# A change to a kernel

A Trainium2 kernel in raw Bass. Each change is traced through the code before it is run; then its result is given, and at the end why.

## The inputs

The reference program's inputs, by name, type and shape:

~~~text
x: float32 [8, 256, 256]
ctx_768: float32 [8, 256, 192]
mask_BxS2_bk0: bool [8, 256]
L0_attn_wq: float32 [16, 256, 16]
L0_attn_bq: float32 [16, 1, 16]
L0_attn_wk: float32 [16, 256, 16]
L0_attn_bk: float32 [16, 1, 16]
L0_attn_wv: float32 [16, 256, 16]
L0_attn_bv: float32 [16, 1, 16]
L0_attn_wo: float32 [256, 256]
L0_attn_bo: float32 [256]
L0_xattn_Wq: float32 [256, 256]
L0_xattn_bq: float32 [256]
L0_xattn_Wk: float32 [192, 256]
L0_xattn_bk: float32 [256]
L0_xattn_Wv: float32 [192, 256]
L0_xattn_bv: float32 [256]
L0_ffn_gate_w: float32 [256, 8]
L0_ffn_Wg: float32 [8, 256, 512]
L0_ffn_Wu: float32 [8, 256, 512]
L0_ffn_Wd: float32 [8, 512, 256]
L1_attn_Wq: float32 [256, 256]
L1_attn_bq: float32 [256]
L1_attn_Wk: float32 [256, 256]
L1_attn_bk: float32 [256]
L1_attn_Wv: float32 [256, 256]
L1_attn_bv: float32 [256]
L1_attn_Wo: float32 [256, 256]
L1_attn_bo: float32 [256]
L1_xattn_ln_x_g: float32 [192]
L1_xattn_ln_x_b: float32 [192]
L1_xattn_ln_l_g: float32 [256]
L1_xattn_ln_l_b: float32 [256]
L1_xattn_qn_g: float32 [64]
L1_xattn_kn_g: float32 [64]
L1_xattn_Wq: float32 [256, 256]
L1_xattn_Wkv: float32 [512, 192]
L1_xattn_Wlkv: float32 [512, 256]
L1_xattn_Wo: float32 [256, 256]
L1_xattn_bo: float32 [256]
L1_ffn_Wr: float32 [256, 8]
L1_ffn_W1: float32 [8, 256, 1024]
L1_ffn_b1: float32 [8, 1024]
L1_ffn_W2: float32 [8, 1024, 256]
L1_ffn_b2: float32 [8, 256]
L2_attn_w_qkv: float32 [256, 768]
L2_attn_w_out: float32 [256, 256]
L2_xattn_Wq: float32 [256, 512]
L2_xattn_Wk: float32 [192, 512]
L2_xattn_Wv: float32 [192, 512]
L2_xattn_Wo: float32 [512, 256]
L2_xattn_bo: float32 [256]
L2_ffn_Ws1: float32 [256, 128]
L2_ffn_Ws2: float32 [128, 256]
L2_ffn_W1: float32 [8, 256, 128]
L2_ffn_W2: float32 [8, 128, 256]
L2_ffn_Wr: float32 [256, 8]
L3_attn_Wq: float32 [256, 1024]
L3_attn_Wk: float32 [256, 1024]
L3_attn_Wv: float32 [256, 1024]
L3_attn_Wo: float32 [1024, 256]
L3_attn_rel_emb: float32 [32, 16]
L3_xattn_Wq: float32 [256, 1024]
L3_xattn_Wk: float32 [192, 1024]
L3_xattn_Wv: float32 [192, 1024]
L3_xattn_Wo: float32 [1024, 256]
L3_xattn_bo: float32 [256]
L3_ffn_shared_w1: float32 [1024, 256]
L3_ffn_shared_w2: float32 [256, 1024]
L3_ffn_experts_w1: float32 [8, 1024, 256]
L3_ffn_experts_w2: float32 [8, 256, 1024]
L3_ffn_gate_w: float32 [8, 256]
~~~

## The kernel

This version passes the check below. Parts that the changes do not touch are left out, as marked.

~~~python
import numpy as np
import concourse.bass as bass
from concourse import mybir
from contextlib import ExitStack
F32 = mybir.dt.float32
F32R = mybir.dt.float32r
BF16 = mybir.dt.bfloat16
U32 = mybir.dt.uint32
U8 = mybir.dt.uint8
ALU = mybir.AluOpType
ACT = mybir.ActivationFunctionType
AX = mybir.AxisListType
ds = bass.ds
P = 128
B, S, D, C = 8, 256, 256, 192
T = B * S
NT = T // P
# ... lines 18 to 42 left out
        self.sem = sem
        self.base = 0
# ... lines 45 to 48 left out
        self.filled, self.freed = filled, freed
        self.per = [0] * 8
        self.where = {}
    def add(self, key, bank):
        self.per[bank] += 1
        self.where[key] = (bank, self.per[bank])
    def bank(self, key):
        return self.where[key][0]
# ... lines 57 to 59 left out
    def done(self, key, i):
        b, n = self.where[key]
        return self.filled[b].at(i, self.per[b], n)
# ... lines 63 to 71 left out
        self.nc, self.dram, self.count = nc, dram, 0
        def sb(name, cols, dt=F32, rows=P):
            return ctx.enter_context(nc.sbuf_tensor(name, [rows, cols], dt))
        def sig(name):
            return Signal(ctx.enter_context(nc.semaphore(name)))
        self.X = sb("X", NT * D)
# ... lines 78 to 89 left out
        self.vare = sb("vare", 64)
        self.rstd = sb("rstd", 64)
        self.mhalf = sb("mhalf", 64)
# ... lines 93 to 105 left out
        self.filled = [sig(f"bank{b}_filled") for b in range(8)]
        self.freed = [sig(f"bank{b}_freed") for b in range(8)]
# ... lines 108 to 120 left out
        self.var_ready = sig("var_ready")
        self.rstd_ready = sig("rstd_ready")
# ... lines 123 to 131 left out
        self.order = ORDER
        self.loaded[0].target, self.loaded[1].target = {}, {}
        self.out_stored = sig("out_stored")
# ... lines 135 to 142 left out
        self.places_ready = sig("places_ready")
        self.slots_ready = sig("slots_ready")
# ... lines 145 to 147 left out
        self.block_stored = [sig("block0_stored"), sig("block1_stored")]
        self.gathered = [sig(f"gathered{k}") for k in range(8)]
        self.xb_high = sig("block_high")
        self.added = sig("choices_added")
# ... lines 152 to 154 left out
        self.up_high, self.up_low = sig("up_high"), sig("up_low")
        self.down_high, self.down_low = sig("down_high"), sig("down_low")
# ... lines 157 to 171 left out
        self.second = [sig("second_max_ready"), sig("second_dve_step"), sig("second_x_final")]
# ... lines 173 to 177 left out
        self.x_done = sig("rows_normalized")
# ... lines 179 to 183 left out
        def sb(name, cols, dt=F32R):
            self.count += 1
            return scope.enter_context(self.nc.sbuf_tensor(f"{name}_{self.count}", [P, cols], dt))
# ... lines 187 to 191 left out
        self.nc, self.dram, self.X, self.W, self.bcast, self.cols = \
# ... lines 193 to 195 left out
        self.rowinv, self.mhalf, self.gates, self.top, self.topi, self.g1 = \
# ... lines 197 to 199 left out
        self.filled, self.freed, self.loaded, self.half_loaded, self.start_loaded, self.bias_loaded = \
# ... lines 201 to 205 left out
        self.scaled, self.pooled, self.norm_ready, self.order, self.out_stored, self.max_moved = \
# ... lines 207 to 209 left out
        self.rows_stored, self.places_ready, self.slots_ready, self.chosen_ready, self.sort_step, self.block_loaded = \
            g.rows_stored, g.places_ready, g.slots_ready, g.chosen_ready, g.sort_step, g.block_loaded
        self.block_stored, self.gathered, self.xb_high, self.added, self.finished, self.up_loaded = \
            g.block_stored, g.gathered, g.xb_high, g.added, g.finished, g.up_loaded
        self.down_loaded, self.up_high, self.up_low, self.down_high, self.down_low, self.mask_ready = \
# ... lines 215 to 222 left out
        self.var_ready, self.rstd_ready, self.inv_ready = g.second_norm
        self.stats, self.meanvar = g.stats[:, 48:96], g.meanvar[:, 16:32]
        self.vare, self.rstd, self.idle = g.vare[:, 32:48], g.rstd[:, 32:48], g.second_idle
        self.count = g.count + 1000
# ... lines 227 to 245 left out
    at, out = 0, {}
# ... lines 247 to 250 left out
def normalize_part1(nc, g, dve, x_at, tiles, t0, step, val, ready=None):
    for t in range(tiles):
        last = nc.vector.bn_stats(g.stats[:, (t0 + t) * 6:(t0 + t) * 6 + 6], x_at(t))
    step(last)
    nc.vector.tensor_copy(g.idle[:, :], g.mhalf[:, 0:1])
    for t in range(tiles):
        last = nc.vector.bn_aggr(g.meanvar[:, (t0 + t) * 2:(t0 + t) * 2 + 2], g.stats[:, (t0 + t) * 6:(t0 + t) * 6 + 6])
    step(last)
    mv = g.meanvar[:, t0 * 2:(t0 + tiles) * 2].rearrange("p (t two) -> p t two", two=2)
    nc.vector.tensor_scalar(g.vare[:, t0:t0 + tiles], mv[:, :, 1], LN_EPS, None, ALU.add)\
        .then_inc((ready or g.var_ready).sem, 1)
def normalize_part2(nc, g, x_at, tiles, t0, out_at=None):
    for t in range(tiles):
        last = nc.vector.tensor_scalar((out_at or x_at)(t), x_at(t), g.meanvar[:, (t0 + t) * 2:(t0 + t) * 2 + 1],
                                       g.rstd[:, t0 + t:t0 + t + 1], ALU.subtract, ALU.mult)
    return last
# ... lines 267 to 269 left out
    def add(self, key, bank):
        self.shared.add((self.tag, key), bank)
    def bank(self, key):
        return self.shared.bank((self.tag, key))
    def before(self, key, i):
        return self.shared.before((self.tag, key), i)
    def done(self, key, i):
        return self.shared.done((self.tag, key), i)
# ... lines 278 to 286 left out
    for part in parts:
        for _ in part:
# ... lines 289 to 311 left out
    order = []
# ... lines 313 to 318 left out
        def sb(name, cols, dt=F32, rows=P):
            g.count += 1
            return scope.enter_context(nc.sbuf_tensor(f"{name}_{g.count}", [rows, cols], dt))
# ... lines 322 to 349 left out
def attention_both(nc, g, name, n, scope, shared, x_ready=None):
    W, lay = g.W[n % 2], layout(name)
    m_ = Joint(nc, g, scope, W)
# ... lines 353 to 357 left out
    raw = [Wf[:, lay_f[f"half{k}"][0]:lay_f[f"half{k}"][0] + 4096] for k in range(2)]
    means = g.small[:, 64:80].rearrange("p (k b) -> p k b", b=B)
    def w(part, k, c0, c1, rows=P):
        first, count = lay[part]
# ... lines 362 to 368 left out
        ring = [0]
# ... lines 370 to 399 left out
    def bank(key):
        return g.psum[u.bank(key)]
    def filled(eng, key):
        eng.wait_ge(g.filled[u.bank(key)].sem, u.done(key, 0))
    def freed(eng, key):
        eng.wait_ge(g.freed[u.bank(key)].sem, u.taken(key, 0))
# ... lines 406 to 416 left out
        for row in (0, 64):
# ... lines 418 to 432 left out
        def claim(key):
            pe.wait_ge(g.freed[u.bank(key)].sem, u.before(key, 0))
            return bank(key)
        def done(key, ins):
            ins.then_inc(g.filled[u.bank(key)].sem, 1)
# ... lines 438 to 556 left out
    def scalar(act):
        def copy(key, out, src, scale=1.0):
# ... lines 559 to 568 left out
        for s in range(FIRST, END):
# ... lines 570 to 586 left out
            if i == 1 and a is not None:
                for part, out, c0, rows in (("xT", m_.xT, 24, (P, P)), ("cT", m_.cT, 28, (P, C - P))):
                    filled(act, (part, a))
                    for k in range(2):
                        r = rows[k]
                        ins = nc.scalar.activation(out[:r, k * S:(k + 1) * S], bank((part, a))[:r, k * S:(k + 1) * S], ACT.Identity,
                                                   scale=m_.cols[:r, c0 + k:c0 + k + 1], bias=m_.cols[:r, c0 + 2 + k:c0 + 3 + k])
# ... lines 594 to 648 left out
    def vector(dve):
        chained = [0]
        def step(ins):
            chained[0] += 1
            ins.then_inc(g.dve_step.sem, 1)
            dve.wait_ge(g.dve_step.sem, g.dve_step.base + chained[0])
# ... lines 655 to 658 left out
        for s in range(FIRST, END):
# ... lines 660 to 688 left out
            if i == 0 and a is not None:
                if x_ready:
                    dve.wait_ge(x_ready.sem, x_ready.base + a + 1)
                for t, src in enumerate(tokens(a)):
                    last = nc.vector.bn_stats(g.stats[:, (4 + t) * 6:(5 + t) * 6], src)
# ... lines 694 to 696 left out
                for t in range(4):
                    last = nc.vector.bn_aggr(g.meanvar[:, (4 + t) * 2:(5 + t) * 2], g.stats[:, (4 + t) * 6:(5 + t) * 6])
# ... lines 699 to 750 left out
        for sig in (g.rms_var, g.rms_ready, g.in_var, g.in_rstd, g.in_normed, g.var_ready, g.rstd_ready, g.x_final, g.routed):
# ... lines 752 to 755 left out
        def sb(name, cols, dt=F32, rows=P):
            g.count += 1
            return scope.enter_context(nc.sbuf_tensor(f"{name}_{g.count}", [rows, cols], dt))
# ... lines 759 to 782 left out
def attention64(nc, g, name, n, scope):
# ... lines 784 to 787 left out
    scale = 1.0 if c.get("noscale") else 0.125
    W, lay = g.W[n % 2], layout(name)
    raw = {part: W[:, lay[part][0]:lay[part][0] + 2 * inner] for part in "qkv"}
    m_ = Wide(nc, g, scope, inner, ctx, t5, raw, g.W[(n + 1) % 2])
# ... lines 792 to 826 left out
    ring = [0]
# ... lines 828 to 843 left out
        t, _, _ = quad(s, T_AT)
# ... lines 845 to 858 left out
    def bank(key):
        return g.psum[u.bank(key)]
    def filled(eng, key):
        eng.wait_ge(g.filled[u.bank(key)].sem, u.done(key, 0))
    def freed(eng, key):
        eng.wait_ge(g.freed[u.bank(key)].sem, u.taken(key, 0))
# ... lines 865 to 871 left out
    with nc.Block() as block:
# ... lines 873 to 900 left out
        def _(pe):
            def claim(key):
                pe.wait_ge(g.freed[u.bank(key)].sem, u.before(key, 0))
                return bank(key)
            def done(key, ins):
                ins.then_inc(g.filled[u.bank(key)].sem, 1)
# ... lines 907 to 916 left out
            def split(part, j):
                pe.wait_ge(g.w_split.sem, g.w_split.base + pieces.index((part, j)) + 1)
# ... lines 919 to 937 left out
            for s in range(STEPS):
# ... lines 939 to 962 left out
                y, yb, yi = quad(s, Y_AT)
# ... lines 964 to 1089 left out
        def _(pool):
# ... lines 1091 to 1094 left out
            def low(part, j):
# ... lines 1096 to 1101 left out
            def power(b):
                pool.wait_ge(g.var_ready.sem, g.var_ready.base + b + 1)
                nc.gpsimd.tensor_tensor(g.rstd[:, 0:2], g.vare[:, 0:2], g.mhalf[:, 0:2], ALU.pow).then_inc(g.rstd_ready.sem, 1)
# ... lines 1105 to 1141 left out
            def step(ins):
                chained[0] += 1
                ins.then_inc(g.dve_step.sem, 1)
                dve.wait_ge(g.dve_step.sem, g.dve_step.base + chained[0])
# ... lines 1146 to 1254 left out
        for half in g.ctx_half:
# ... lines 1256 to 1264 left out
    for sig in (g.max_ready, g.inv_ready, g.prob_scaled):
        sig.base += 4 * LAST
    for sig in (g.w_high, g.w_split):
# ... lines 1268 to 1278 left out
        def sb(name, cols, dt=F32):
            g.count += 1
            return scope.enter_context(nc.sbuf_tensor(f"{name}_{g.count}", [P, cols], dt))
# ... lines 1282 to 1286 left out
        self.raw = W[:, 0:6 * D]
# ... lines 1288 to 1298 left out
class Small:
    def __init__(self, nc, g, scope, early, V, alibi, causal):
        def sb(name, cols, dt=F32, rows=P):
            g.count += 1
            return scope.enter_context(nc.sbuf_tensor(f"{name}_{g.count}", [rows, cols], dt))
        def brief(name, cols, dt=F32, rows=P):
            g.count += 1
            return early.enter_context(nc.sbuf_tensor(f"{name}_{g.count}", [rows, cols], dt))
# ... lines 1307 to 1323 left out
        self.packed, self.offset, self.unit = brief("packed", HB), brief("offsetcols", 4), brief("unitcol", 1)
# ... lines 1325 to 1329 left out
def attention16(nc, g, name, n, scope, shared, early=None, guest=None):
# ... lines 1331 to 1334 left out
    m_ = Small(nc, g, scope, early or scope,
               [W[:, 5120 + k * VC:5120 + (k + 1) * VC] for k in range(3)] + [g.W[(n + 1) % 2][:, 7 * VC:8 * VC] if guest else W[:, 3 * VC:4 * VC]],
               alibi, causal)
    m_.probT.append(W[:, 4096:5120])
    raw = {part: W[:, lay[part][0]:lay[part][0] + 1024].rearrange("p (g c) -> p g c", c=32)[:, :, 0:16] for part in "qk"}
    raw["v"] = W[:, lay["v"][0]:lay["v"][0] + 2 * D]
    def split(w_, part):
        at = "qkv".index(part) * 512
        to = w_[:, at:at + 512]
        return to if part == "v" else to.rearrange("p (g d) -> p g d", d=16)
    def selection(qk, hl, p):
        at = ((2 * qk + hl) * 2 + p) * P
# ... lines 1347 to 1350 left out
    N_AT, OX_AT, OT_AT, Y_AT, VALUES_AT = S_AT + 8, (26, 30), 32, 33, 7
# ... lines 1352 to 1376 left out
        ring = [0]
# ... lines 1378 to 1427 left out
    def bank(key):
        return g.psum[u.bank(key)]
    def filled(eng, key):
        eng.wait_ge(g.filled[u.bank(key)].sem, u.done(key, 0))
    def freed(eng, key):
        eng.wait_ge(g.freed[u.bank(key)].sem, u.taken(key, 0))
    def rows(h):
        return HB * (h % 2), HB * (h % 2) + HB
# ... lines 1436 to 1486 left out
        def claim(key):
            pe.wait_ge(g.freed[u.bank(key)].sem, u.before(key, 0))
            return bank(key)
        def done(key, ins):
            ins.then_inc(g.filled[u.bank(key)].sem, 1)
# ... lines 1492 to 1775 left out
        for part in "qkv":
# ... lines 1777 to 1842 left out
    def gpsimd(pool):
# ... lines 1844 to 1852 left out
        for qk in range(2):
            for at, hl in ((SLOT_H0, 0), (SLOT_H1Q, qk), (SLOT_LQ, 1 - qk)):
                first = (2 * qk + hl) * 2 * P
# ... lines 1856 to 1899 left out
    def vector(dve):
        chained = [0]
        def step(ins):
            chained[0] += 1
            ins.then_inc(g.dve_step.sem, 1)
            dve.wait_ge(g.dve_step.sem, g.dve_step.base + chained[0])
# ... lines 1906 to 1924 left out
        last = nc.vector.tensor_copy(g.idle[:, :], g.mhalf[:, 0:1])
        if causal:
            three = lambda t: t[:, :].rearrange("p (n c) -> p n c", c=P)[:, ::2, :]
            last = nc.vector.tensor_copy(three(m_.mask3), m_.hide[:, :].unsqueeze(1).to_broadcast([P, 2, P]))
        if alibi:
            dve.wait_ge(g.pool_step.sem, g.pool_step.base + POOL_STEPS)
            slots = m_.by_slot[:, :].bitcast(F32).rearrange("p (k g c) -> p k g c", k=2, c=HB)
# ... lines 1932 to 1939 left out
            last = nc.vector.tensor_tensor(at(1, POS_AT + 3), at(0, POS_AT).bitcast(F32), m_.slopes[:, :], ALU.subtract)
# ... lines 1941 to 2119 left out
    sig = g.loaded[n % 2]
    W = g.W[n % 2]
    count = 0
    for part, (first, cols) in lay.items():
# ... lines 2124 to 2128 left out
    sig.target[n] = sig.base
class Dense:
    def __init__(self, nc, g, scope):
        def sb(name, cols, dt=F32R):
            g.count += 1
            return scope.enter_context(nc.sbuf_tensor(f"{name}_{g.count}", [P, cols], dt))
        self.upH, self.upL = [sb("upH0", 2048), sb("upH1", 2048)], [sb("upL0", 2048), sb("upL1", 2048)]
        self.downH, self.downL = [sb("downH0", 1024), sb("downH1", 1024)], [sb("downL0", 1024), sb("downL1", 1024)]
        self.hH, self.hL = sb("hH", 2048), sb("hL", 2048)
# ... lines 2138 to 2140 left out
def experts_dense(nc, g, name, n, scope):
    m_ = Dense(nc, g, scope)
    W, lay = g.W[n % 2], layout(name)
    raw = [W[:, lay[f"half{k}"][0]:lay[f"half{k}"][0] + 3072] for k in range(2)]
# ... lines 2145 to 2168 left out
    def bank(key):
        return g.psum[u.bank(key)]
    def filled(eng, key):
        eng.wait_ge(g.filled[u.bank(key)].sem, u.done(key, 0))
    def freed(eng, key):
        eng.wait_ge(g.freed[u.bank(key)].sem, u.taken(key, 0))
    def split(eng, sig, e):
        eng.wait_ge(sig.sem, sig.base + e + 1)
# ... lines 2177 to 2181 left out
    with nc.Block() as block:
# ... lines 2183 to 2190 left out
            def claim(key):
                pe.wait_ge(g.freed[u.bank(key)].sem, u.before(key, 0))
                return bank(key)
            def done(key, ins):
                ins.then_inc(g.filled[u.bank(key)].sem, 1)
# ... lines 2196 to 2271 left out
        def _(act):
# ... lines 2273 to 2278 left out
            def down_high(e):
# ... lines 2280 to 2286 left out
                    nc.scalar.activation(g.xH[:, at], bank(("X", c, k))[:, :], ACT.Copy).then_inc(g.x_high.sem, 1)
# ... lines 2288 to 2330 left out
        def _(pool):
            def low(sig, high, out, src, h_, e):
# ... lines 2333 to 2365 left out
        def _(dve):
            chained = [0]
            def step(ins):
                chained[0] += 1
                ins.then_inc(g.dve_step.sem, 1)
                dve.wait_ge(g.dve_step.sem, g.dve_step.base + chained[0])
# ... lines 2372 to 2375 left out
                    nc.vector.tensor_tensor(g.xL[:, at], bank(("X", c, k))[:, :], g.xH[:, at].bitcast(F32), ALU.subtract)\
                        .then_inc(g.freed[u.bank(("X", c, k))].sem, 1)
# ... lines 2378 to 2408 left out
            def complete(c):
                for k in range(2):
                    freed(dve, ("y", NU - PAIRS + c, k))
                normalize_part1(nc, g, dve, x_at(c), 4, 4 * c, step, None)
# ... lines 2413 to 2441 left out
    for sig in (g.h_low, g.h_high):
# ... lines 2443 to 2453 left out
class Units:
    def __init__(self, nc, g, scope):
        def sb(name, cols, dt=F32R):
            g.count += 1
            return scope.enter_context(nc.sbuf_tensor(f"{name}_{g.count}", [P, cols], dt))
# ... lines 2459 to 2461 left out
def experts_by_batch(nc, g, name, n, scope):
# ... lines 2463 to 2475 left out
    ex, w1, w2 = (g.small[:, k * NT:k * NT + B] for k in range(3))
    high, low = (a[:, :].rearrange("p (k t) -> p k t", k=2) for a in (g.xH, g.xL))
    both = lambda a: a.rearrange("p (k t) -> p k t", k=2)
    piece = lambda a, q: a.rearrange("p (k c) -> p k c", k=2)[:, :, q * 256:(q + 1) * 256]
    def bank(key):
        return g.psum[u.bank(key)]
    def filled(eng, key):
        eng.wait_ge(g.filled[u.bank(key)].sem, u.done(key, 0))
# ... lines 2484 to 2486 left out
    def split(eng, sig, j):
        eng.wait_ge(sig.sem, sig.base + j + 1)
    with nc.Block() as block:
# ... lines 2490 to 2508 left out
            def claim(key):
                pe.wait_ge(g.freed[u.bank(key)].sem, u.before(key, 0))
                return bank(key)
            def done(key, ins):
                ins.then_inc(g.filled[u.bank(key)].sem, 1)
# ... lines 2514 to 2557 left out
        def _(act):
# ... lines 2559 to 2563 left out
            def down_high(j):
# ... lines 2565 to 2599 left out
        def _(pool):
            def power(b):
                pool.wait_ge(g.var_ready.sem, g.var_ready.base + b + 1)
                nc.gpsimd.tensor_tensor(g.rstd[:, 2 * b:2 * b + 2], g.vare[:, 2 * b:2 * b + 2], g.mhalf[:, 0:2], ALU.pow).then_inc(g.rstd_ready.sem, 1)
# ... lines 2604 to 2616 left out
        def _(dve):
            chained = [0]
            def step(ins):
                chained[0] += 1
                ins.then_inc(g.dve_step.sem, 1)
                dve.wait_ge(g.dve_step.sem, g.dve_step.base + chained[0])
# ... lines 2623 to 2643 left out
            for j in range(NU):
                b, k = divmod(j, 2)
                for f2 in range(4):
# ... lines 2647 to 2651 left out
                    nc.vector.tensor_copy(m_.hH[:, at], bank(key)[:, :]).then_inc(g.h_high.sem, 1)
# ... lines 2653 to 2655 left out
                if k == 0 and b:
                    dve.wait_ge(g.rstd_ready.sem, g.rstd_ready.base + b)
# ... lines 2658 to 2668 left out
            dve.wait_ge(g.rstd_ready.sem, g.rstd_ready.base + B)
# ... lines 2670 to 2687 left out
SLOTS = 23
TILES = 2 * SLOTS
class Sparse:
    def __init__(self, nc, g, scope, other, raw):
        def sb(name, cols, dt=F32R):
            g.count += 1
            return scope.enter_context(nc.sbuf_tensor(f"{name}_{g.count}", [P, cols], dt))
        self.upH, self.upL = [sb("upH0", 2048), sb("upH1", 2048)], [sb("upL0", 2048), sb("upL1", 2048)]
        self.downH, self.downL = [sb("downH0", 2048), sb("downH1", 2048)], [sb("downL0", 2048), sb("downL1", 2048)]
        self.hH, self.hL = sb("hH", 2048), sb("hL", 2048)
# ... lines 2698 to 2704 stand in the diff
            nonlocal at
            at += cols
            return other[:, at - cols:at]
        self.first, self.second, self.rank, self.tmp = small(NT * E), small(NT * E), small((NT + 1) * E), small(2 * NT * E)
# ... lines 2709 to 2712 left out
        self.highi, self.lowi = small(2 * NT).bitcast(U32), small(2 * NT).bitcast(U32)
        self.found, self.token = small(2 * TILES), small(TILES)
        self.at_tile = small(NT * TILES).bitcast(BF16)
        self.tile_row = other[:, 4096:4096 + 2 * NT * TILES].bitcast(BF16)
        self.at_slot = other[:, 6144:8192].bitcast(BF16)
# ... lines 2718 to 2723 stand in the diff
        self.expert = sb("blockexpert", SLOTS + 1, U32)
def experts_sparse(nc, g, name, n, scope):
    W, lay = g.W[n % 2], layout(name)
    raw = [W[:, lay[f"half{k}"][0]:lay[f"half{k}"][0] + 4096] for k in range(2)]
    gate = W[:, lay["gate"][0]:lay["gate"][0] + 2 * E]
    m_ = Sparse(nc, g, scope, g.W[(n + 1) % 2], raw)
# ... lines 2730 to 2736 stand in the diff
        return q if q < FRONT else q - SLOTS
    def weights_of(q):
        return 0 if q < FRONT else min(q - FRONT + 1, SLOTS + 1)
# ... lines 2740 to 2746 stand in the diff
    for c in range(PAIRS):
        for k in range(2):
# ... lines 2749 to 2751 left out
    for q in range(NQ):
# ... lines 2753 to 2756 left out
        if q == FRONT - 1:
            u.add("source", 7)
# ... lines 2759 to 2764 stand in the diff
        eng.wait_ge(g.filled[u.bank(key)].sem, u.done(key, 0))
    def freed(eng, key):
        eng.wait_ge(g.freed[u.bank(key)].sem, u.taken(key, 0))
    def split(eng, sig, w):
        eng.wait_ge(sig.sem, sig.base + w + 1)
    with nc.Block() as block:
        @block.sync
        def _(sp):
            def load_weights(w):
                if w <= SLOTS:
                    if w == 1:
                        sp.wait_ge(g.slots_ready.sem, g.slots_ready.base + 1)
# ... lines 2777 to 2780 left out
                if w >= 2:
                    split(sp, g.up_low, w - 2)
                sp.dma_start(raw[w % 2][:, 0:2048], src[:, 0:2048]).then_inc(g.up_loaded[w % 2].sem, 16)
# ... lines 2784 to 2806 stand in the diff
                pe.wait_ge(g.freed[u.bank(key)].sem, u.before(key, 0))
                return bank(key)
            def done(key, ins):
                ins.then_inc(g.filled[u.bank(key)].sem, 1)
# ... lines 2811 to 2827 left out
            def sources():
                pe.wait_ge(g.places_ready.sem, g.places_ready.base + 3)
# ... lines 2830 to 2853 left out
            for q in range(NQ):
# ... lines 2855 to 2877 left out
                if q + 1 < NQ and block_of(q + 1) is not None:
# ... lines 2879 to 2882 left out
                    for k in range(2):
                        for t in range(2):
# ... lines 2885 to 2890 stand in the diff
                        freed(pe, ("u", q, f // 2))
                    for t in range(2):
                        c0 = f * S + t * P
                        for at, (h_, w_) in enumerate(((m_.hH, m_.downH), (m_.hH, m_.downL), (m_.hL, m_.downH))):
                            mm = nc.tensor.matmul(to[:, t * D:(t + 1) * D], h_[:, c0:c0 + P], w_[w % 2][:, f * D:(f + 1) * D],
# ... lines 2896 to 2898 left out
        def _(act):
# ... lines 2900 to 2910 left out
            def down_high(w):
# ... lines 2912 to 2914 left out
                nc.scalar.activation(m_.downH[w % 2][:, :], raw[w % 2][:, 2048:4096], ACT.Copy).then_inc(g.down_high.sem, 1)
# ... lines 2916 to 2919 left out
            def hidden_high(q, f2):
                act.wait_ge(g.h_raw.sem, g.h_raw.base + 4 * q + f2 + 1)
                nc.scalar.activation(m_.hH[:, f2 * 512:(f2 + 1) * 512], bank(("u", q, f2))[:, :], ACT.Copy).then_inc(g.h_high.sem, 1)
            def finish(b):
# ... lines 2924 to 2928 left out
                act.wait_ge(g.rstd_ready.sem, g.rstd_ready.base + b + 1)
# ... lines 2930 to 2939 left out
            down_high(0)
# ... lines 2941 to 2943 left out
                    .then_inc(g.freed[u.bank(("lg", c))].sem, 1)
# ... lines 2945 to 2957 stand in the diff
                    hidden_high(q, 0)
# ... lines 2959 to 2965 left out
                for b in completed(late(q) - 1):
                    finish(b)
                if q + 1 < NQ and block_of(q + 1) is not None:
                    key, jj = ("xT", q + 1), block_of(q + 1)
                    filled(act, key)
# ... lines 2971 to 2977 stand in the diff
            nc.gpsimd.memset(m_.all[:, :], 1.0)
# ... lines 2979 to 2985 left out
            def low(w):
# ... lines 2987 to 2995 stand in the diff
                for t in range(2):
                    i = 2 * j + t
                    nc.gpsimd.indirect_dma_start(m_.xb[j % 2][:, t * D:(t + 1) * D], None, rows_x,
                                                 bass.IndirectOffsetOnAxis(ap=m_.source[:, i:i + 1], axis=0)).then_inc(g.block_loaded[j % 2].sem, 16)
            split(pool, g.up_high, 0)
            nc.gpsimd.tensor_tensor(m_.upL[0][:, :], raw[0][:, 0:2048], m_.upH[0][:, :].bitcast(F32), ALU.subtract).then_inc(g.up_low.sem, 1)
# ... lines 3002 to 3004 left out
            nc.gpsimd.tensor_tensor(m_.downL[0][:, :], raw[0][:, 2048:4096], m_.downH[0][:, :].bitcast(F32), ALU.subtract).then_inc(g.down_low.sem, 1)
            pool.wait_ge(g.rows_stored.sem, g.rows_stored.base + 16)
            pool.wait_ge(g.slots_ready.sem, g.slots_ready.base + 3)
            fetch(0)
# ... lines 3009 to 3033 stand in the diff
            def step(ins):
                chained[0] += 1
                ins.then_inc(g.dve_step.sem, 1)
                dve.wait_ge(g.dve_step.sem, g.dve_step.base + chained[0])
# ... lines 3038 to 3042 left out
            ex, w1, w2 = (g.small[:, k * NT:(k + 1) * NT] for k in (1, 2, 3))
            def choose():
                filled(dve, "tokens")
                step(nc.vector.tensor_copy(g.g1[:, 0:NT * E], bank("tokens")[:, 0:NT * E]))
                nc.vector.tensor_copy(g.idle[:, :], g.mhalf[:, 0:1]).then_inc(g.freed[u.bank("tokens")].sem, 1)
# ... lines 3048 to 3058 left out
                nc.vector.tensor_tensor(m_.chosen[:, 0:128], m_.first, m_.second, ALU.add).then_inc(g.chosen_ready.sem, 1)
            def place():
# ... lines 3061 to 3063 left out
                nc.vector.tensor_copy(g.idle[:, :], g.mhalf[:, 0:1]).then_inc(g.freed[u.bank("rank")].sem, 1)
# ... lines 3065 to 3072 left out
                nc.vector.tensor_copy(g.idle[:, :], g.mhalf[:, 0:1]).then_inc(g.freed[u.bank("count")].sem, 1)
# ... lines 3074 to 3078 left out
                nc.vector.tensor_copy(m_.expert[:, 0:SLOTS], m_.expf).then_inc(g.slots_ready.sem, 1)
# ... lines 3080 to 3085 left out
                nc.vector.tensor_copy(m_.slots[:, :], m_.slotf).then_inc(g.slots_ready.sem, 1)
            each = lambda a, c: a.rearrange("p (i c) -> p i c", c=c)
            def mark_tiles():
                dve.wait_ge(g.slots_ready.sem, g.slots_ready.base + 2)
                nc.vector.tensor_scalar(m_.highi, m_.slots[:, :], 7, None, ALU.logical_shift_right)
                step(nc.vector.tensor_scalar(m_.lowi, m_.slots[:, :], P - 1, None, ALU.bitwise_and))
                nc.vector.tensor_copy(m_.high, m_.highi)
                step(nc.vector.tensor_copy(m_.low, m_.lowi))
# ... lines 3094 to 3103 stand in the diff
            def find_tokens():
                filled(dve, "source")
# ... lines 3106 to 3113 stand in the diff
                step(nc.vector.tensor_tensor(w2, ex, w1, ALU.mult))
            for c in range(PAIRS):
# ... lines 3116 to 3120 left out
            nc.vector.tensor_scalar(m_.step256, g.iota[:, :], 256.0, None, ALU.mult)
            step(nc.vector.tensor_tensor(pair(m_.tri), g.iota[:, :].unsqueeze(2).to_broadcast([P, E, E]), iota2, ALU.is_gt))
# ... lines 3123 to 3141 stand in the diff
                if j is None:
                    b = batch_of(q)
                    ins = nc.vector.tensor_tensor(m_.R[:, 2 * b * D:2 * (b + 1) * D], bank(key)[:, :], g.X[:, 2 * b * D:2 * (b + 1) * D], ALU.add)
# ... lines 3145 to 3151 stand in the diff
                if q:
                    take_y(q - 1)
                if q == 1:
                    place()
# ... lines 3156 to 3159 left out
                for f2 in range(4):
                    key = ("u", q, f2)
                    at = slice(f2 * 512, (f2 + 1) * 512)
                    if late(q) < 0:
                        dve.wait_ge(g.h_raw.sem, g.h_raw.base + 4 * q + f2 + 1)
                        nc.vector.tensor_copy(m_.hH[:, at], bank(key)[:, :]).then_inc(g.h_high.sem, 1)
# ... lines 3166 to 3170 left out
                if q + 1 < NQ and block_of(q + 1) is not None:
                    key, jj = ("xT", q + 1), block_of(q + 1)
# ... lines 3173 to 3184 stand in the diff
    def __init__(self, nc, g, scope):
        def sb(name, cols, dt=F32R):
            g.count += 1
            return scope.enter_context(nc.sbuf_tensor(f"{name}_{g.count}", [P, cols], dt))
# ... lines 3189 to 3195 left out
def experts_masked(nc, g, name, n, scope):
# ... lines 3197 to 3224 left out
    def bank(key):
        return g.psum[u.bank(key)]
    def filled(eng, key):
        eng.wait_ge(g.filled[u.bank(key)].sem, u.done(key, 0))
    def freed(eng, key):
        eng.wait_ge(g.freed[u.bank(key)].sem, u.taken(key, 0))
    def split(eng, sig, e):
        eng.wait_ge(sig.sem, sig.base + order.index(e) + 1)
# ... lines 3233 to 3237 left out
    with nc.Block() as block:
# ... lines 3239 to 3243 left out
            def claim(key):
                pe.wait_ge(g.freed[u.bank(key)].sem, u.before(key, 0))
                return bank(key)
            def done(key, ins):
                ins.then_inc(g.filled[u.bank(key)].sem, 1)
# ... lines 3249 to 3363 left out
        def _(pool):
            def low(e):
# ... lines 3366 to 3378 left out
        def _(dve):
            chained = [0]
            def step(ins):
                chained[0] += 1
                ins.then_inc(g.dve_step.sem, 1)
                dve.wait_ge(g.dve_step.sem, g.dve_step.base + chained[0])
# ... lines 3385 to 3387 left out
            def low(i):
# ... lines 3389 to 3393 left out
            def complete(c):
                for k in range(2):
                    filled(dve, ("y", c, k))
                    xa = g.X[:, (4 * c + 2 * k) * D:(4 * c + 2 * k + 2) * D]
                    nc.vector.tensor_tensor(xa, bank(("y", c, k))[:, :], xa, ALU.add).then_inc(g.freed[u.bank(("y", c, k))].sem, 1)
                for k in range(2):
                    freed(dve, ("y", c, k))
                normalize_part1(nc, g, dve, x_at(c), 4, 4 * c, step, None)
# ... lines 3402 to 3419 left out
            nc.vector.tensor_copy(g.idle[:, :], g.mhalf[:, 0:1]).then_inc(g.freed[u.bank("tokens")].sem, 1)
# ... lines 3421 to 3448 left out
    g.var_ready.base += PAIRS
    g.rstd_ready.base += PAIRS
# ... lines 3451 to 3457 stand in the diff
        dram[f"L2_ffn.e{e}"] = dram["L2_ffn.experts"][e, :, :]
    with ExitStack() as ctx:
# ... lines 3460 to 3499 left out
        while n < len(order):
            with ExitStack() as scope:
# ... lines 3502 to 3506 left out
                elif order[n] == "L1_attn":
                    with ExitStack() as early:
                        first = narrow(n, scope, early)
                    second = attention_both(nc, Beside(g), order[n + 1], n + 1, scope, shared, g.x_final)
# ... lines 3511 to 3519 left out
def arrange(inp, order):
    a = {k: np.asarray(v) for k, v in inp.items()}
    out = {}
    def tiles(w, cols=None):
        rows = -(-w.shape[0] // P) * P
# ... lines 3525 to 3535 left out
    def rows(*vs):
        return np.ascontiguousarray(np.concatenate([np.broadcast_to(v.reshape(1, -1), (P, v.size)) for v in vs], 1))
# ... lines 3538 to 3641 left out
~~~

## The check

Each version is built for the chip and then run in the instruction-level simulator with its race detector on. The run must end, and the outputs must be finite and agree with the reference within bounds. A version can fail by a data race, a semaphore race, a deadlock, NaN or inf, wrong values, a read of memory that it has not written, or a refusal by the build. The simulator fills memory that was never written with NaN and refuses most reads of bytes that still belong to an earlier tile.

## Change 1, to the kernel above

~~~diff
--- before.py
+++ after.py
@@ -2698,7 +2698,7 @@
         self.R = other[:, 0:4096]
         self.xb = [other[:, 4096:4608], other[:, 4608:5120]]
         self.yb = [other[:, 5120:5632], other[:, 5632:6144]]
-        self.yg = [raw[i // 16][:, D * (i % 16):D * (i % 16 + 1)] for i in range(2 * NT)]
+        self.yg = [raw[b // 4][:, 4 * D * (b % 4):4 * D * (b % 4 + 1)] for b in range(B)]
         self.xbH, self.xbL = ([a.rearrange("p (k t) -> p k t", k=2)[:, :, i * S:(i + 1) * S] for i in range(2)] for a in (g.xH, g.xL))
         at = 2048
         def small(cols):
@@ -2718,6 +2718,8 @@
         self.logits = other[:E, 0:T]
         self.gateH, self.gateL = sb("gateH", 2 * E), sb("gateL", 2 * E)
         self.source = sb("slot_tokens", TILES, U32)
+        self.place = sb("slot_places", TILES, U32)
+        self.offset, self.choice = sb("row_offsets", 2 * NT, F32), sb("choice_tiles", 2 * NT, F32)
         self.chosen = sb("chosen", 136, BF16)
         self.below, self.all = sb("below", P, BF16), sb("allones", P, BF16)
         self.slots = sb("slots", 32, U32)
@@ -2730,7 +2732,7 @@
     FRONT = 4
     NQ = SLOTS + B
     SETS = SLOTS + 2 if FRONT < B else SLOTS + 1
-    rows_x, slots_y = g.dram["rows_x"], g.dram["slots_y"]
+    rows_x, rows_y = g.dram["rows_x"], g.dram["rows_y"]
     def block_of(q):
         return q - FRONT if FRONT <= q < FRONT + SLOTS else None
     def batch_of(q):
@@ -2740,7 +2742,10 @@
     def late(q):
         return q - FRONT - SLOTS
     def completed(l):
-        return range(2 * (l - 1), 2 * l) if 1 <= l < B - FRONT else range(0)
+        return range(max(2 * l - 1, 0), 2 * l + 1) if 0 <= l < B - FRONT else range(0)
+    def next_weights(q):
+        w = weights_of(q)
+        return w + 1 if last_unit(w) == q and w + 1 < SETS else None
     def last_unit(w):
         return FRONT - 1 if w == 0 else FRONT + w - 1 if w <= SLOTS else NQ - 1
     u = g.uses()
@@ -2759,6 +2764,7 @@
         if q + 1 < NQ and block_of(q + 1) is not None:
             u.add(("xT", q + 1), 6 + q % 2)
         u.add(("y", q), 4 + q % 2)
+    u.add("last", 4 + NQ % 2)
     def bank(key):
         return g.psum[u.bank(key)]
     def filled(eng, key):
@@ -2784,23 +2790,30 @@
                 if w >= 2:
                     split(sp, g.down_low, w - 2)
                 sp.dma_start(raw[w % 2][:, 2048:4096], src[:, 2048:4096]).then_inc(g.down_loaded[w % 2].sem, 16)
-            def store_block(j):
-                freed(sp, ("y", FRONT + j))
-                sp.dma_start(slots_y[j * S:(j + 1) * S, :].rearrange("(t p) d -> p t d", p=P), m_.yb[j % 2].rearrange("p (t d) -> p t d", d=D))\
-                    .then_inc(g.block_stored[j % 2].sem, 16)
+            def load_choices(b):
+                filled(sp, ("u", FRONT + SLOTS + b // 4, b % 4))
+                for k in range(2):
+                    sp.dma_start(m_.yg[b][:, 2 * k * D:2 * (k + 1) * D].rearrange("p (t d) -> p t d", d=D),
+                                 rows_y[k * T + b * S:k * T + (b + 1) * S, :].rearrange("(t p) d -> p t d", p=P)).then_inc(g.gathered[b].sem, 16)
             sp.dma_start(rows_x.rearrange("(t p) d -> p t d", p=P), g.X[:, :].rearrange("p (t d) -> p t d", d=D)).then_inc(g.rows_stored.sem, 16)
             for w in range(1, SETS):
                 load_weights(w)
-                if w >= 4:
-                    store_block(w - 4)
-            for j in range(SETS - 4, SLOTS):
-                store_block(j)
+            split(sp, g.up_low, SETS - 1)
+            split(sp, g.down_low, SETS - 1)
+            for parity in range(2):
+                sig = g.block_stored[parity]
+                sp.wait_ge(sig.sem, sig.base + 32 * ((SLOTS + 1 - parity) // 2))
+            for b in range(B):
+                load_choices(b)
             out = g.dram["out"]
-            for b in range(B):
+            for b in range(B - 1):
                 sp.wait_ge(g.finished.sem, g.finished.base + b + 1)
                 sp.dma_start(out[b * S:(b + 1) * S, :].rearrange("(t p) d -> p t d", p=P),
                              g.X[:, 2 * b * D:2 * (b + 1) * D].rearrange("p (t d) -> p t d", d=D)).then_inc(g.out_stored.sem, 16)
-            sp.wait_ge(g.out_stored.sem, 16 * B)
+            for t in (NT - 2, NT - 1):
+                sp.wait_ge(g.x_done.sem, g.x_done.base + t - NT + 3)
+                sp.dma_start(out[t * P:(t + 1) * P, :], g.X[:, t * D:(t + 1) * D]).then_inc(g.out_stored.sem, 16)
+            sp.wait_ge(g.out_stored.sem, 16 * (B + 1))
         @block.tensor
         def _(pe):
             def claim(key):
@@ -2885,6 +2898,18 @@
                             mm = nc.tensor.transpose(to[:, k * S + t * P:k * S + (t + 1) * P], m_.xb[jj % 2][:, t * D + k * P:t * D + (k + 1) * P], g.ident[:, :])
                     done(("xT", q + 1), mm)
                 split(pe, g.down_low, w)
+                if q == NQ - 1:
+                    for t, key in enumerate((("y", q), "last")):
+                        to = claim(key)
+                        for f in range(8):
+                            if t == 0 and f % 2 == 0:
+                                freed(pe, ("u", q, f // 2))
+                            c0 = f * S + t * P
+                            for at, (h_, w_) in enumerate(((m_.hH, m_.downH), (m_.hH, m_.downL), (m_.hL, m_.downH))):
+                                mm = nc.tensor.matmul(to[:, 0:D], h_[:, c0:c0 + P], w_[w % 2][:, f * D:(f + 1) * D],
+                                                      start=(f == 0 and at == 0), stop=(f == 7 and at == 2))
+                        done(key, mm)
+                    continue
                 to = claim(("y", q))
                 for f in range(8):
                     if f % 2 == 0:
@@ -2945,13 +2970,9 @@
             act.wait_ge(g.chosen_ready.sem, g.chosen_ready.base + 1)
             nc.scalar.activation(g.small[:, NT:2 * NT], g.small[:, NT:2 * NT], ACT.Exp).then_inc(g.act_step.sem, 1)
             for q in range(NQ):
-                after = weights_of(q) + 1 if last_unit(weights_of(q)) == q and weights_of(q) + 1 < SETS else None
+                after = next_weights(q)
                 hidden(q, 0)
                 hidden(q, 1)
-                if q == 2:
-                    act.wait_ge(g.places_ready.sem, g.places_ready.base + 1)
-                    nc.scalar.activation(m_.tile_row.rearrange("p (i c) -> p i c", c=2 * TILES)[:, :, 0:TILES],
-                                         m_.at_tile.rearrange("p (i c) -> p i c", c=TILES), ACT.Copy, scale=m_.row).then_inc(g.places_ready.sem, 1)
                 if after is not None:
                     up_high(after)
                 if late(q) >= 0:
@@ -2971,7 +2992,7 @@
                     nc.scalar.activation(m_.xbH[jj % 2], bank(key)[:, :].rearrange("p (k t) -> p k t", k=2), ACT.Copy).then_inc(g.xb_high.sem, 1)
                 if after is not None:
                     down_high(after)
-            for b in range(2 * (B - FRONT - 2), B):
+            for b in completed(B - FRONT - 1):
                 finish(b)
         @block.gpsimd
         def _(pool):
@@ -2987,9 +3008,18 @@
                 split(pool, g.up_high, w)
                 nc.gpsimd.tensor_tensor(m_.upL[w % 2][:, :], raw[w % 2][:, 0:2048], m_.upH[w % 2][:, :].bitcast(F32), ALU.subtract)\
                     .then_inc(g.up_low.sem, 1)
-                split(pool, g.down_high, w)
-                nc.gpsimd.tensor_tensor(m_.downL[w % 2][:, :], raw[w % 2][:, 2048:4096], m_.downH[w % 2][:, :].bitcast(F32), ALU.subtract)\
-                    .then_inc(g.down_low.sem, 1)
+            def scatter(j, t):
+                if t == 0:
+                    freed(pool, ("y", FRONT + j))
+                    if j:
+                        sig = g.block_stored[(j - 1) % 2]
+                        pool.wait_ge(sig.sem, sig.base + 32 * ((j + 1) // 2))
+                else:
+                    sig = g.block_stored[j % 2]
+                    pool.wait_ge(sig.sem, sig.base + 32 * (j // 2) + 16)
+                i = 2 * j + t
+                nc.gpsimd.indirect_dma_start(rows_y, bass.IndirectOffsetOnAxis(ap=m_.place[:, i:i + 1], axis=0),
+                                             m_.yb[j % 2][:, t * D:(t + 1) * D], None).then_inc(g.block_stored[j % 2].sem, 16)
             def fetch(j):
                 if j >= 2:
                     filled(pool, ("xT", FRONT + j - 2))
@@ -3009,25 +3039,20 @@
             fetch(1)
             for w in range(1, SETS):
                 low(w)
+                if w >= 3:
+                    scatter(w - 3, 1)
                 if w + 1 < SLOTS:
                     fetch(w + 1)
-            def power(b):
-                pool.wait_ge(g.var_ready.sem, g.var_ready.base + b + 1)
-                nc.gpsimd.tensor_tensor(g.rstd[:, 2 * b:2 * b + 2], g.vare[:, 2 * b:2 * b + 2], g.mhalf[:, 0:2], ALU.pow).then_inc(g.rstd_ready.sem, 1)
-            split(pool, g.up_low, SETS - 1)
-            split(pool, g.down_low, SETS - 1)
-            for parity in range(2):
-                sig = g.block_stored[parity]
-                pool.wait_ge(sig.sem, sig.base + 16 * ((SLOTS + 1 - parity) // 2))
-            for t in range(NT):
-                for k in range(2):
-                    nc.gpsimd.indirect_dma_start(m_.yg[2 * t + k], None, slots_y,
-                                                 bass.IndirectOffsetOnAxis(ap=m_.slots[:, k * NT + t:k * NT + t + 1], axis=0))\
-                        .then_inc(g.gathered[t // 2].sem, 16)
-                if t in (9, 11):
-                    power(t // 2 - 4)
-            for b in range(2, B):
-                power(b)
+                if w >= 2:
+                    scatter(w - 2, 0)
+            scatter(SLOTS - 1, 1)
+            def power(i, t0, tiles):
+                pool.wait_ge(g.var_ready.sem, g.var_ready.base + i + 1)
+                nc.gpsimd.tensor_tensor(g.rstd[:, t0:t0 + tiles], g.vare[:, t0:t0 + tiles], g.mhalf[:, 0:tiles], ALU.pow).then_inc(g.rstd_ready.sem, 1)
+            for b in range(B - 1):
+                power(b, 2 * b, 2)
+            power(B - 1, NT - 2, 1)
+            power(B, NT - 1, 1)
         @block.vector
         def _(dve):
             chained = [0]
@@ -3094,10 +3119,12 @@
                 nc.vector.tensor_tensor(each(m_.at_tile, TILES), m_.count[:, 0:TILES].unsqueeze(1).to_broadcast([P, 2 * NT, TILES]),
                                         m_.high.unsqueeze(2).to_broadcast([P, 2 * NT, TILES]), ALU.is_equal).then_inc(g.places_ready.sem, 1)
                 dve.wait_ge(g.places_ready.sem, g.places_ready.base + 1)
-                for k in range(2):
-                    half = slice(k * NT, (k + 1) * NT)
-                    nc.vector.tensor_tensor(each(m_.tile_row, 2 * TILES)[:, half, TILES:2 * TILES], each(m_.at_tile, TILES)[:, half, :],
-                                            m_.count[:, 0:NT].unsqueeze(2).to_broadcast([P, NT, TILES]), ALU.mult)
+                nc.vector.tensor_scalar(m_.offset[:, :], m_.low, m_.row, None, ALU.subtract)
+                step(nc.vector.tensor_scalar(m_.choice[:, :], m_.count[:, 0:2 * NT], float(2 * NT), None, ALU.subtract))
+                for part, factor in enumerate((m_.offset, m_.choice)):
+                    ins = nc.vector.tensor_tensor(each(m_.tile_row, 2 * TILES)[:, :, part * TILES:(part + 1) * TILES], each(m_.at_tile, TILES),
+                                                  factor[:, :].unsqueeze(2).to_broadcast([P, 2 * NT, TILES]), ALU.mult)
+                ins.then_inc(g.places_ready.sem, 1)
             def mark_slots():
                 nc.vector.tensor_tensor(each(m_.at_slot, P), m_.count.unsqueeze(1).to_broadcast([P, 2 * NT, P]),
                                         m_.low.unsqueeze(2).to_broadcast([P, 2 * NT, P]), ALU.is_equal).then_inc(g.places_ready.sem, 1)
@@ -3106,8 +3133,10 @@
                 step(nc.vector.tensor_copy(m_.found, bank("source")[:, 0:2 * TILES]))
                 nc.vector.tensor_copy(g.idle[:, :], g.mhalf[:, 0:1]).then_inc(g.freed[u.bank("source")].sem, 1)
                 step(nc.vector.scalar_tensor_tensor(out=m_.token, in0=m_.found[:, TILES:2 * TILES], scalar=float(P), op0=ALU.mult,
-                                                    in1=m_.found[:, 0:TILES], op1=ALU.add))
-                nc.vector.tensor_copy(m_.source[:, :], m_.token).then_inc(g.slots_ready.sem, 1)
+                                                    in1=m_.found[:, 0:TILES], op1=ALU.subtract))
+                step(nc.vector.tensor_scalar(m_.token, m_.token, m_.row, float(2 * T), ALU.add, ALU.add))
+                step(nc.vector.tensor_copy(m_.place[:, :], m_.token))
+                nc.vector.tensor_scalar(m_.source[:, :], m_.place[:, :], T - 1, None, ALU.bitwise_and).then_inc(g.slots_ready.sem, 1)
                 dve.wait_ge(g.act_step.sem, g.act_step.base + 1)
                 step(nc.vector.tensor_scalar(w1, ex, 1.0, None, ALU.add))
                 step(nc.vector.reciprocal(w1, w1))
@@ -3123,19 +3152,24 @@
             choose()
             def rows(t):
                 return m_.R[:, t * D:(t + 1) * D]
-            def add_choices(t):
-                r = rows(t)
-                step(nc.vector.scalar_tensor_tensor(out=r, in0=m_.yg[2 * t], scalar=w1[:, t:t + 1], op0=ALU.mult, in1=r, op1=ALU.add))
-                nc.vector.scalar_tensor_tensor(out=r, in0=m_.yg[2 * t + 1], scalar=w2[:, t:t + 1], op0=ALU.mult, in1=r, op1=ALU.add)\
-                    .then_inc(g.added.sem, 1)
+            def add_choices(t, onto):
+                r, yg = rows(t), m_.yg[t // 2]
+                first, second = (yg[:, (2 * k + t % 2) * D:(2 * k + t % 2 + 1) * D] for k in range(2))
+                step(nc.vector.scalar_tensor_tensor(out=r, in0=first, scalar=w1[:, t:t + 1], op0=ALU.mult, in1=onto, op1=ALU.add))
+                return nc.vector.scalar_tensor_tensor(out=r, in0=second, scalar=w2[:, t:t + 1], op0=ALU.mult, in1=r, op1=ALU.add)
             def complete(b):
-                dve.wait_ge(g.gathered[b].sem, g.gathered[b].base + 64)
-                add_choices(2 * b)
-                add_choices(2 * b + 1)
-                dve.wait_ge(g.added.sem, g.added.base + 2 * b + 2)
+                dve.wait_ge(g.gathered[b].sem, g.gathered[b].base + 32)
+                add_choices(2 * b, rows(2 * b))
+                step(add_choices(2 * b + 1, rows(2 * b + 1)))
                 normalize_part1(nc, g, dve, lambda t: rows(2 * b + t), 2, 2 * b, step, None)
                 nc.vector.tensor_scalar(g.negmax[:, 2 * b:2 * b + 2], g.meanvar[:, 4 * b:4 * b + 4].rearrange("p (t two) -> p t two", two=2)[:, :, 0],
                                         -1.0, None, ALU.mult).then_inc(g.centered.sem, 1)
+            def end_tile(t, key, n_):
+                filled(dve, key)
+                step(nc.vector.tensor_tensor(rows(t), bank(key)[:, 0:D], rows(t), ALU.add))
+                normalize_part1(nc, g, dve, lambda _: rows(t), 1, t, step, None)
+                dve.wait_ge(g.rstd_ready.sem, g.rstd_ready.base + n_ + 1)
+                normalize_part2(nc, g, lambda _: rows(t), 1, t, lambda _: g.X[:, t * D:(t + 1) * D]).then_inc(g.x_done.sem, 1)
             def take_y(q):
                 key, j = ("y", q), block_of(q)
                 filled(dve, key)
@@ -3145,7 +3179,7 @@
                 else:
                     if j >= 2:
                         sig = g.block_stored[j % 2]
-                        dve.wait_ge(sig.sem, sig.base + 16 * (j // 2))
+                        dve.wait_ge(sig.sem, sig.base + 32 * (j // 2))
                     ins = nc.vector.tensor_copy(m_.yb[j % 2], bank(key)[:, :])
                 ins.then_inc(g.freed[u.bank(key)].sem, 1)
             for q in range(NQ):
@@ -3173,12 +3207,18 @@
                     dve.wait_ge(g.xb_high.sem, g.xb_high.base + jj + 1)
                     nc.vector.tensor_tensor(m_.xbL[jj % 2], bank(key)[:, :].rearrange("p (k t) -> p k t", k=2), m_.xbH[jj % 2].bitcast(F32), ALU.subtract)\
                         .then_inc(g.freed[u.bank(key)].sem, 1)
+                after = next_weights(q)
+                if after is not None:
+                    split(dve, g.down_high, after)
+                    nc.vector.tensor_tensor(m_.downL[after % 2][:, :], raw[after % 2][:, 2048:4096], m_.downH[after % 2][:, :].bitcast(F32), ALU.subtract)\
+                        .then_inc(g.down_low.sem, 1)
                 for b in completed(late(q)):
                     complete(b)
-            take_y(NQ - 1)
-            freed(dve, ("y", NQ - 1))
-            for b in range(2 * (B - FRONT - 1), B):
-                complete(b)
+            dve.wait_ge(g.gathered[B - 1].sem, g.gathered[B - 1].base + 32)
+            for t in (NT - 2, NT - 1):
+                step(add_choices(t, g.X[:, t * D:(t + 1) * D]))
+            end_tile(NT - 2, ("y", NQ - 1), B - 1)
+            end_tile(NT - 1, "last", B)
             g.dve_step.base += chained[0]
     u.finish(1)
 class Masked:
@@ -3451,7 +3491,7 @@
 def decoder(nc, dram, out, order):
     dram = dict(dram, out=out)
     dram["rows_x"] = nc.dram_tensor("rows_x", (T, D), F32, kind="Internal").ap()
-    dram["slots_y"] = nc.dram_tensor("slots_y", (SLOTS * S, D), F32, kind="Internal").ap()
+    dram["rows_y"] = nc.dram_tensor("rows_y", (2 * T + P, D), F32, kind="Internal").ap()
     dram["L3_ffn.half0"] = dram["L3_ffn.experts"][E, :, :]
     dram.pop("L3_ffn.half1")
     for e in range(E + 1):
~~~

### Trace

1. Inventory, in diff order.
- `yg` becomes 8 blocks of 4*D = 1024 columns in `raw`. New tiles are `place` (46 U32), `offset` and `choice` (32 F32 each).
- `slots_y` becomes `rows_y`, with 2T+P = 4224 rows. `completed` changes, `next_weights` is new, and use `"last"` joins bank 4+31%2 = 5.
- SP: `store_block` goes. `load_choices`, waits on `up_low`, `down_low` and `block_stored`, and a split last output store on `x_done` arrive.
- PE: the last unit writes its two token tiles to two banks.
- ACT: the `tile_row` scaling goes and the last `finish` range changes.
- Pool: `downL` for w>=1 goes, `scatter` replaces the gathers, and `power` is reshaped.
- DVE: builds all of `tile_row`, computes `place` and `source`, makes `downL`, and has new `add_choices`, `complete` and `end_tile`.

2. Does the place arithmetic hold? `offset` = low - row and `choice` = count - 32. Every value lies in -127..127 or -32..-1, so bf16 is exact. For slot p of a tile holding row r of choice column i, found gives p-r and i-32. Then 128(i-32) - (p-r) + p + 4096 = 128i + r, which is k*T + t*128 + r. An empty slot gives 4096+p, at most 4223, inside 4224 rows. `& 2047` gives t*128+r, or p for an empty slot. The values are right, and one scatter never repeats an index, as the Trainium skill's page "DMA: Bandwidth & Descriptors" requires of a scatter.

3. Same-engine reads on DVE: `offset` comes before the stepped `choice`, and both products follow that wait. `token` is stepped twice, `place` is stepped, and `source` carries the third `slots_ready`. Pool waits for `base + 3`, so both index tables have landed before `fetch` and `scatter`.

4. `places_ready`: `at_tile` gives 1, the second product gives 2 and `mark_slots` gives 3. All three are now DVE increments, and PE waits for 3. The first product has no increment but precedes the others on the strict FIFO engine. Could `m_.row` be unwritten when DVE reads it? Its writer is in left-out lines. It formerly fed an ACT scale, so its [P,1] use is known, but its ordering against DVE is not printed.

5. `tile_row` covers 4096..5567 and overlaps `xb` and `yb[0]`. Fetches follow `slots_ready` 3, which follows `filled(dve, "source")`, so the matmuls have finished reading it.

6. Scatter waits. Iteration w=2 issues scatter(0,0). Iteration w=3 issues scatter(0,1) after parity 0 reaches 16, then scatter(1,0) after parity 0 reaches 32. For j=2, t=0 waits for parity 1 at 32 and t=1 waits for parity 0 at 48. Iteration w=24 issues (21,1) and (22,0), and (22,1) comes after the loop. Each scatter waits for the one before it, so the shared spare rows 4096+p are never written by two in flight. Totals are 32*12 and 32*11, matching SP's `32 * ((SLOTS + 1 - parity) // 2)`.

7. `yb` reuse: `take_y` of block j waits for 32*(j//2). For j=2 that is 32, meaning both scatters of block 0. For j=22 it is 352, meaning 11 blocks of parity 0. The count is exact.

8. Could Pool and DVE block each other? `take_y(FRONT+j)` runs in DVE unit j+5 and needs scatter(j-2,1), issued at w=j+1 after `low(j+1)`. That needs `up_high(j+1)`, which ACT issues in unit j+3. Scatter(w-2,0) needs `take_y(w+2)`, the start of DVE unit w+3. PE unit w+3 needs `up_low` only for w, already produced, and `fetch(w+1)` comes before that scatter. No cycle forms.

9. `downL` on DVE: `next_weights` yields 1 at q=3, and so on to 24 at q=26, once each. Pool made set 0, for 25 increments in all. Is increment 1 ordered before DVE's? PE waits for `down_low` 0 before y(0), and DVE takes y(0) in unit 1, well before unit 3, so it is. WAR: set after-2 was last used in unit q-1 (or earlier), and DVE took y(q-1) at the start of unit q. Raw data is ordered by `split(dve, g.down_high, after)`. ACT issues that `down_high` at the end of unit q without needing this DVE step; its load needs `down_low` of after-2, already given. The SP reload waits for `down_low`, which now covers the DVE read.

10. `load_choices`: both splits wait for set 24, so raw[0] and raw[1] have been read by Pool and DVE, and DVE's reads come after ACT's. Column pieces 0,1 are choice 0 and 2,3 are choice 1; `(2 * k + t % 2) * D` reads the same places. Two DMAs give 32 and the wait is for the full 32. Every row below 4096 has one slot, so all are written. The extra wait on u(27,b) or u(28,b-4) is met before the matching `complete`: b=0 in unit 27, 1 and 2 in 28, 3 and 4 in 29, 5 and 6 in 30. The last scatter needs only `take_y(26)` at the start of unit 27, so `complete(0)` can proceed.

11. R availability: batch 4 is written in unit 28 and used in 29. Batch 5 is written in 29 and batch 6 at the start of 30, and both are used at the end of 30. Batch 7 starts from `g.X` instead. `finish` handles 0, then 1,2, then 3,4, then 5,6 after the loop: seven in all, matching SP's seven `finished` waits.

12. Last unit: y(30) is in bank 4, `"last"` in bank 5 after y(29), which `take_y(29)` frees in unit 30. DVE reads bank 4 while PE writes bank 5, so no bank is shared. Each group starts its own bank. Neither is freed afterwards, but no later claim in this function needs it, and this layer writes `out`.

13. Tail counts: `var_ready` reaches 7 from `complete`, then 8 and 9. Pool `power(7,14,1)` and `power(8,15,1)` match DVE waits 8 and 9. `out_stored` gets 7+2 = 9 increments of 16, equal to `16 * (B + 1)`. `x_done` waits are 1 and 2 with two DVE increments. Whether the left-out body of `finish` also touches it is not visible.

14. Space: 184+128+128 = 440 bytes more per partition; the total cannot be formed. The new operations are plain SBUF DVE forms with F32 scalars, or a U32 mask like `lowi`'s.

15. Weighing: no printed line gives a fault. The riskiest new access is the serialized scatter into `rows_y` with its `yb` reuse, closed by the `32 * ((j + 1) // 2)` and `32 * (j // 2)` waits. What remains open is the writer of `m_.row`, `x_done` inside `finish`, and space. The forecast is a pass.

Verdict before the run: it passes the check (chance of passing: 80 in 100).

### Result

The version passed the check. It also gave the right result on a Trainium2 chip.

## Why change 1 passed

A near version failed with a data race:

~~~text
RaceCondition: Single-core race (core 0)
WRITE(rows_y) without proper synchronization with prior op WRITE(rows_y) that updates block1_stored to 48, but this WRITE only waited on block1_stored >= 32. Both are SDMA packets (numbered per (queue, engine) ring, over the whole run, in the order their producers registered them): prior is packet #20 on SWDGE queue 0 (qPoolDynamic) engine 15; current is packet #21 on SWDGE queue 0 (qPoolDynamic) engine 15: same ring (engine 15), but no packet from #20 up to (not including) #21 carries DMB or WB, and a bit on the later packet itself orders nothing before it. Remedy: DMB or WB on the earlier pa [cut]
[cut]
~~~

From that version to this one:

~~~diff
--- before.py
+++ after.py
@@ -3009,13 +3009,16 @@
                 nc.gpsimd.tensor_tensor(m_.upL[w % 2][:, :], raw[w % 2][:, 0:2048], m_.upH[w % 2][:, :].bitcast(F32), ALU.subtract)\
                     .then_inc(g.up_low.sem, 1)
-            def scatter(j):
-                freed(pool, ("y", FRONT + j))
-                if j:
-                    sig = g.block_stored[(j - 1) % 2]
-                    pool.wait_ge(sig.sem, sig.base + 32 * ((j + 1) // 2))
-                for t in range(2):
-                    i = 2 * j + t
-                    nc.gpsimd.indirect_dma_start(rows_y, bass.IndirectOffsetOnAxis(ap=m_.place[:, i:i + 1], axis=0),
-                                                 m_.yb[j % 2][:, t * D:(t + 1) * D], None).then_inc(g.block_stored[j % 2].sem, 16)
+            def scatter(j, t):
+                if t == 0:
+                    freed(pool, ("y", FRONT + j))
+                    if j:
+                        sig = g.block_stored[(j - 1) % 2]
+                        pool.wait_ge(sig.sem, sig.base + 32 * ((j + 1) // 2))
+                else:
+                    sig = g.block_stored[j % 2]
+                    pool.wait_ge(sig.sem, sig.base + 32 * (j // 2) + 16)
+                i = 2 * j + t
+                nc.gpsimd.indirect_dma_start(rows_y, bass.IndirectOffsetOnAxis(ap=m_.place[:, i:i + 1], axis=0),
+                                             m_.yb[j % 2][:, t * D:(t + 1) * D], None).then_inc(g.block_stored[j % 2].sem, 16)
             def fetch(j):
                 if j >= 2:
@@ -3037,8 +3040,11 @@
             for w in range(1, SETS):
                 low(w)
+                if w >= 3:
+                    scatter(w - 3, 1)
                 if w + 1 < SLOTS:
                     fetch(w + 1)
                 if w >= 2:
-                    scatter(w - 2)
+                    scatter(w - 2, 0)
+            scatter(SLOTS - 1, 1)
             def power(i, t0, tiles):
                 pool.wait_ge(g.var_ready.sem, g.var_ready.base + i + 1)
~~~

The weakest place is the new scatter into `rows_y`. An empty slot at position p gets row 4096+p, so two tiles that both have slot p empty write the same spare row. Two scatters in flight can then collide.

The near version issued both halves of a block in one loop with no wait between them. Its message names a write that brings `block1_stored` to 48 and a later write that had waited only for 32. Parity 1 stands at 32 after block 1, so 48 is the first half of block 3. The later write is then likely its second half. The 32 fits the wait before block 2, and block 3's own wait was on the other parity. The message puts both packets on one ring with no barrier between them. The Trainium skill's page "DMA: Bandwidth & Descriptors" likewise says one engine or queue does not order two DMA writes; only the full completion count does.

This version splits the halves. `pool.wait_ge(sig.sem, sig.base + 32 * (j // 2) + 16)` holds the second half: 48 for j=3. The first half waits for the previous block through `32 * ((j + 1) // 2)`. No two scatters are in flight together. The loop gives 23 first halves and 22 second halves, and `scatter(SLOTS - 1, 1)` adds the last, so SP's totals of 384 and 352 are met.

The trace in hindsight. The forecast was right. Step 6 decided it: it ran the waits 16, 32 and 48, found that "Each scatter waits for the one before it", and tied this to the spare rows found in step 2. Step 15 quotes only the waits between blocks and the `yb` reuse wait; the wait that the near version lacked is the `+ 16` one, which step 6 had covered. One sentence of step 14 is too broad: not every new DVE operation is a plain SBUF form, since the add in `end_tile` reads `bank(key)`, a PSUM bank, as step 12 had seen. It did no harm, because that add has only one PSUM input. Steps 4, 13 and 14 left open the writer of `m_.row`, `x_done` inside `finish`, and the space total. The pass settles that the build had room and that the simulator found no fault in the other two; their lines remain unprinted. The chip gave the right result in its own run.

To carry over. When indirect scatters send unused slots to shared spare rows, check that each scatter waits for the full completion count of the one before it, between the halves of one block as well as between blocks.
